# A change to a kernel

A Trainium2 kernel in raw Bass. Each change is traced through the code before it is run; then its result is given, and at the end why.

## The inputs

From the reference program:

~~~python
kernel_name = 'mk_metaformer_d1_conv_nchw1024_568e23'
~~~

The reference program's inputs, by name, type and shape:

~~~text
x: float32 [16, 1024, 12, 16]
L0_conv_cheb: float32 [3, 1024, 1024]
L0_conv_W1: float32 [12]
L0_conv_W2: float32 [16, 12]
L0_conv_W3: float32 [16]
L0_conv_bs: float32 [1, 1024, 1024]
L0_conv_Vs: float32 [1024, 1024]
L0_conv_U1: float32 [1024]
L0_conv_U2: float32 [16, 1024]
L0_conv_U3: float32 [16]
L0_conv_be: float32 [1, 12, 12]
L0_conv_Ve: float32 [12, 12]
L0_conv_Theta: float32 [3, 16, 16]
L0_ffn_W_base: float32 [1024, 1024]
L0_ffn_b_base: float32 [1024]
L0_ffn_gate_W: float32 [10, 1024]
L0_ffn_gate_b: float32 [10]
L0_ffn_lora_down: float32 [10, 4, 1024]
L0_ffn_lora_up: float32 [10, 1024, 4]
~~~

## The kernel

This version passes the check below. Parts that the changes do not touch are left out, as marked.

~~~python
import concourse.bass as bass
from concourse import mybir
from contextlib import ExitStack
B, N, T, F, K = 16, 1024, 12, 16, 3
P = 128
NT = N // P
C = T * F
HC = C // 2
HT = T // 2
KC = K * C
EXP, RANK = 10, 4
GC = EXP + EXP * RANK
# ... lines 13 to 21 left out
def metaformer_program(nc, a, out):
# ... lines 23 to 25 left out
    def wait(eng, sem, value):
        if not (isinstance(value, int) and value <= 0):
            eng.wait_ge(sem, value)
    y_d = nc.dram_tensor("y_scratch", (B, P, NT, 2, KC), f16).ap()
    lr_d = nc.dram_tensor("lr_scratch", (B, 48, 2, N), f16).ap()
    x2_d = nc.dram_tensor("x2_scratch", (B, N, C), f32).ap()
# ... lines 32 to 35 left out
    with root:
# ... lines 37 to 67 left out
        with mid:
            msb, mps, msem = make(mid)
            cheb = msb("cheb", [P, K, NT, N])
            vt = msb("vt_split", [P, 2, NT, N], f16)
            with ExitStack() as st:
# ... lines 73 to 75 left out
                vmax = sb("vmax", [P, NT])
                chmax = sb("chmax", [P, K, NT])
                wmax = sb("wmax", [P, 8])
                wstage = sb("wstage", [P, N])
                gstage = sb("gstage", [P, NT, GC])
                ua = sb("ua", [P, NT, 18])
                uas = sb("uas", [HC, 18])
# ... lines 83 to 85 left out
                thr = sb("thr", [HC, K, F])
# ... lines 87 to 89 left out
                be = sb("be", [T, T])
# ... lines 91 to 93 left out
                xr = sb("xr", [HC, 2, N])
                junk = sb("junk", [HC, N], f16)
                turn = sb("turn", [HC, 2])
                nmean = sb("nmean", [HC, 2])
# ... lines 98 to 102 left out
                rs = sb("rs", [HC, 2])
                nmr = sb("nmr", [HC, 2])
                qt = sb("qt", [HC, 2, 18])
                qs = sb("qs", [HC, 2, 18])
                dg = sb("dg", [HC, 2, F])
                rg = sb("rg", [F, 80])
                xt = sb("xt", [HC, 2, 2, 2, N], f16)
                zt = sb("zt", [T, T])
                tht = sb("tht", [T, T])
                sgt = sb("sgt", [T, 64])
                emx = sb("emx", [T, 1])
                eex = sb("eex", [T, T])
                esm = sb("esm", [T, 1])
                erc = sb("erc", [T, 1])
                et = sb("et", [T, T])
                etr = sb("etr", [T, 2, HT, F])
                er = sb("er", [HC, 2, 16])
                kf = sb("kf", [HC, 2, K, T, F])
                kx = sb("kx", [HC, 2, 2, 2, KC], f16)
                klf = sb("klf", [HC, 2, P])
                kl = sb("kl", [HC, 2, 2, 2, P], f16)
                mh = sb("mh", [112, 2, 512], f16)
                lrt = sb("lrt", [112, N], f16)
                yt = sb("yt", [P, 4, 2, KC], f16)
                p_y = ps("p_y", [P, 2, 2, 512])
                p_t = ps("p_t", [P, 2, 512])
                p_s = ps("p_s", [P, 512])
                p_e = ps("p_e", [P, 512])
                names = ("c uas uasc aA allA pA vs vmax aB allB pB cheb w chmax wmax aC gd allC pC vh vl cp nmean sq newt rs nmr v q qt qs dg rg rgs "
                         "prod zt tanh sg el emx eex erc et etr erep er kf klf kh kl klh kll tr xth xtl lr lrh lrl lrst y yh yl").split()
                s = {n: sem("s1_" + n) for n in names}
                s_x = [sem(f"s1_x{i}") for i in range(2)]
                s_yst = [sem(f"s1_ystore{i}") for i in range(4)]
                def batch_steps(eng, step):
                    step(0, 0, None, 0)
                    step(1, 1, 0, 0)
                    with eng.Fori(1, B // 2 - 1) as d:
                        step(2 * d, 0, 2 * d - 1, d)
                        step(2 * d + 1, 1, 2 * d, d)
                    step(B - 2, 0, B - 3, B // 2 - 1)
                    step(B - 1, 1, B - 2, B // 2 - 1)
                    step(None, 0, B - 1, None)
                with nc.Block() as block:
                    @block.sync
                    def _(sp):
                        sp.dma_start(xf[:, 0], x_b[0]).then_inc(s_x[0], 16)
                        sp.dma_start(ua[:, :, :], a["ua"].rearrange("(t p) c -> p t c", p=P)).then_inc(s["c"], 16)
                        for dst, src in ((ident, "ident"), (lrm, "lrm"), (sel_t, "sel_t"), (sel_u3, "sel_u3"), (sel_f, "sel_f"),
                                         (thr, "thr"), (w2r, "w2r"), (w3r, "w3r"), (iw, "iw"), (be, "be"), (vet, "vet")):
                            d = dst[:, :, :] if len(dst.shape) == 3 else dst[:, :]
                            sp.dma_start(d, a[src]).then_inc(s["c"], 16)
                        sp.dma_start(xf[:, 1], x_b[1]).then_inc(s_x[1], 16)
                        def step(i, par, p, load):
                            if load:
                                sp.wait_ge(s["tr"], 4 * i + 4)
                                sp.dma_start(xf[:, par], x_b[i + 2]).then_inc(s_x[par], 16)
                            if p is not None:
# ... lines 160 to 177 left out
                    @block.gpsimd
                    def _(pool):
                        nc.gpsimd.memset(ones[:, :], 1.0 / N).then_inc(s_rootc, 1)
                        nc.gpsimd.memset(amax[:, :], 0.0).then_inc(s_rootc, 1)
                        nc.gpsimd.memset(klf[:, :, :], 0.0).then_inc(s_rootc, 1)
                        nc.gpsimd.memset(rg[:, :], 0.0).then_inc(s_rootc, 1)
                        nc.gpsimd.memset(sgt[:, :], 0.0).then_inc(s_rootc, 1)
                        pool.wait_ge(s["aA"], 4)
                        nc.gpsimd.partition_all_reduce(am_all[:, 0:4], amax[:, 0:4], P, ABSMAX).then_inc(s["allA"], 1)
                        pool.dma_start(cheb[:, 1], a["vst"].rearrange("(t p) n -> p t n", p=P)).then_inc(s["vs"], 16)
                        for k in (0, 2):
                            pool.dma_start(cheb[:, k], a["cheb"][:, k]).then_inc(s["cheb"], 16)
                        pool.dma_start(gstage[:, :, :], a["gt"].rearrange("(t p) e -> p t e", p=P)).then_inc(s["gd"], 16)
                        pool.dma_start(wstage[:, :], a["wt"][P:2 * P, :]).then_inc(s["w"], 16)
                        def x_low(i, par):
                            pool.wait_ge(s["xth"], 2 * i + 1)
                            nc.gpsimd.tensor_tensor(turn[:, :], rs[:, :], nmr[:, :], ALU.mult)
                            for h in range(2):
                                nc.gpsimd.tensor_scalar(xr[:, h, :], xr[:, h, :], rs[:, h:h + 1], nmr[:, h:h + 1],
                                                        ALU.mult, ALU.add).then_inc(s["v"], 1)
                                pool.wait_ge(s["v"], 2 * i + h + 1)
                                pool.wait_ge(s["xth"], 2 * i + 2)
                                nc.gpsimd.tensor_tensor(xt[:, par, 1, h], xr[:, h, :], xt[:, par, 0, h], ALU.subtract).then_inc(s["xtl"], 1)
                        x_low(0, 0)
                        pool.wait_ge(s["aB"], 1)
                        nc.gpsimd.partition_all_reduce(am_all[:, VS:VS + 1], amax[:, VS:VS + 1], P, ABSMAX).then_inc(s["allB"], 1)
                        x_low(1, 1)
                        pool.wait_ge(s["vl"], NT)
                        pool.dma_start(cheb[:, 1], a["cheb"][:, 1]).then_inc(s["cheb"], 16)
                        with pool.Fori(1, B // 2 - 1) as d:
                            x_low(2 * d, 0)
                            x_low(2 * d + 1, 1)
                            pool.wait_ge(s["wmax"], d)
                            pool.dma_start(wstage[:, :], a["wt"].rearrange("(t p) o -> t p o", p=P)[d + 1]).then_inc(s["w"], 16)
                        x_low(B - 2, 0)
                        x_low(B - 1, 1)
                        pool.wait_ge(s["wmax"], NT - 1)
                        pool.dma_start(wstage[:, :], a["wt"][0:P, :]).then_inc(s["w"], 16)
                        pool.wait_ge(s["aC"], 3)
                        nc.gpsimd.partition_all_reduce(am_all[:, CHEB:8], amax[:, CHEB:8], P, ABSMAX).then_inc(s["allC"], 1)
                    @block.vector
                    def _(dve):
                        def linker(sem_):
                            count = [0]
                            def link(ins):
                                count[0] += 1
                                ins.then_inc(sem_, 1)
                                dve.wait_ge(sem_, count[0])
                            return link
                        def powers(link, lo, hi):
                            link(nc.vector.tensor_scalar(am_all[:, lo:hi], am_all[:, lo:hi], 1e-30, None, ALU.max))
                            link(nc.vector.tensor_scalar(p2[:, lo:hi].bitcast(u32), am_all[:, lo:hi].bitcast(u32), 0x7F800000,
                                                         None, ALU.bitwise_and))
                            link(nc.vector.reciprocal(rp2[:, lo:hi], p2[:, lo:hi]))
                        dve.wait_ge(s["c"], 16 * 12)
                        dve.wait_ge(s_rootc, 5)
                        nc.vector.tensor_reduce(amax[0:HC, THETA:THETA + 1], thr[:, :, :], AX.XY, ALU.max,
                                                apply_absolute_value=True).then_inc(s["aA"], 1)
                        nc.vector.tensor_copy(amax[0:T, W1:W1 + 1], iw[:, 12:13]).then_inc(s["aA"], 1)
                        nc.vector.tensor_reduce(amax[0:HC, W2:W2 + 1], w2r[:, :], AX.X, ALU.max,
                                                apply_absolute_value=True).then_inc(s["aA"], 1)
                        nc.vector.tensor_copy(amax[0:HC, W3:W3 + 1], w3r[:, :]).then_inc(s["aA"], 1)
                        dve.wait_ge(s["uas"], 1)
                        nc.vector.tensor_scalar(uas[:, :], p_s[0:HC, 0:18], float(N), None, ALU.mult).then_inc(s["uasc"], 1)
                        dve.wait_ge(s["allA"], 1)
                        link = linker(s["pA"])
                        powers(link, THETA, W3 + 1)
                        link(nc.vector.tensor_tensor(fac[:, 5:6], p2[:, W1:W1 + 1], p2[:, W2:W2 + 1], ALU.mult))
                        link(nc.vector.tensor_tensor(fac[:, 0:1], fac[:, 5:6], p2[:, W3:W3 + 1], ALU.mult))
                        link(nc.vector.tensor_scalar(lrm[:, :], lrm[:, :], 1.0 / (X_UP * K_UP), None, ALU.mult))
                        link(nc.vector.tensor_scalar(thr[:, :, :], thr[:, :, :], rp2[0:HC, THETA:THETA + 1], None, ALU.mult))
                        link(nc.vector.tensor_scalar(w2r[:, :], w2r[:, :], rp2[0:HC, W2:W2 + 1], None, ALU.mult))
                        link(nc.vector.tensor_scalar(w3r[:, :], w3r[:, :], rp2[0:HC, W3:W3 + 1], None, ALU.mult))
                        link(nc.vector.tensor_scalar(iw[:, 12:13], iw[:, 12:13], rp2[0:T, W1:W1 + 1], None, ALU.mult))
                        def lr_low(p, h):
                            if p is None:
                                return
                            dve.wait_ge(s["lrh"], 2 * p + h + 1)
                            wait(dve, s["lrst"], 32 * p)
                            nc.vector.scalar_tensor_tensor(lrt[:, 512 * h:512 * h + 512], p_t[0:112, h, :], 1.0 / (X_UP * K_UP),
                                                           mh[:, h, :], ALU.mult, ALU.subtract).then_inc(s["lrl"], 1)
                        def y_low(p, t):
                            if p is None:
                                return
                            dve.wait_ge(s["yh"], 8 * p + t + 1)
                            nc.vector.scalar_tensor_tensor(
                                yt[:, t % 4, 1, :].rearrange("p (h c) -> p h c", h=2), p_y[:, t % 2, :, 0:KC // 2],
# ... lines 265 to 271 stand in the diff
                            dve.wait_ge(s["w"], 16 * NT if isinstance(d, int) and d == 0 else 16 * d)
                            nc.vector.tensor_reduce(wmax[:, bass.ts(d, 1)], wstage[:, :], AX.X, ALU.max,
                                                    apply_absolute_value=True).then_inc(s["wmax"], 1)
                        def vs_max(lo, hi):
                            for t in range(lo, hi):
                                if t == 0:
                                    dve.wait_ge(s["vs"], 16)
                                nc.vector.tensor_reduce(vmax[:, t:t + 1], cheb[:, 1, t, :], AX.X, ALU.max,
                                                        apply_absolute_value=True).then_inc(s["vmax"], 1)
                        def vs_scale():
                            dve.wait_ge(s["vmax"], NT)
                            nc.vector.tensor_reduce(amax[:, VS:VS + 1], vmax[:, :], AX.X, ALU.max).then_inc(s["aB"], 1)
                            dve.wait_ge(s["allB"], 1)
                            link = linker(s["pB"])
                            powers(link, VS, VS + 1)
                            link(nc.vector.tensor_scalar(fac[:, 1:2], p2[:, VS:VS + 1], 1.0 / (V_UP * SIG_UP), None, ALU.mult))
                            link(nc.vector.tensor_scalar(fac[:, 4:5], rp2[:, VS:VS + 1], V_UP, None, ALU.mult))
                        def v_low(t):
                            dve.wait_ge(s["vh"], t + 1)
                            nc.vector.scalar_tensor_tensor(vt[:, 1, t, :], cheb[:, 1, t, :], fac[:, 4:5], vt[:, 0, t, :],
                                                           ALU.mult, ALU.subtract).then_inc(s["vl"], 1)
                        def factors(p, pp, meanwhile):
                            dve.wait_ge(s["erep"], p + 1)
                            nc.vector.tensor_copy(er[:, :, :], p_e[0:HC, 64:96].rearrange("p (h u) -> p h u", h=2)).then_inc(s["er"], 1)
                            dve.wait_ge(s["er"], p + 1)
                            wait(dve, s["klh"], p)
                            wait(dve, s["kll"], p)
                            for h in range(2):
                                nc.vector.tensor_scalar(klf[:, h, 0:48], w2r[:, :], er[:, h, 12:13], None, ALU.mult).then_inc(s["klf"], 1)
                            nc.vector.tensor_scalar(klf[:, :, 64:112].rearrange("p h (g u) -> p h g u", g=4),
                                                    er[:, :, 0:12].unsqueeze(2).broadcast_to([HC, 2, 4, T]),
                                                    w3r[:, 0:1], None, ALU.mult).then_inc(s["klf"], 1)
                            wait(dve, s["kh"], p)
                            wait(dve, s["kl"], p)
                            for h in range(2):
                                nc.vector.tensor_tensor(kf[:, h], er[:, h, 0:12].unsqueeze(1).unsqueeze(3).broadcast_to([HC, K, T, F]),
                                                        thr[:, :, :].unsqueeze(2).broadcast_to([HC, K, T, F]), ALU.mult).then_inc(s["kf"], 1)
                            dve.wait_ge(s["klh"], p + 1)
                            nc.vector.scalar_tensor_tensor(kl[:, pp, 1], klf[:, :, :], K_UP, kl[:, pp, 0], ALU.mult,
                                                           ALU.subtract).then_inc(s["kll"], 1)
                            meanwhile()
                            dve.wait_ge(s["kh"], p + 1)
                            nc.vector.scalar_tensor_tensor(kx[:, pp, 1], kf[:, :, :, :, :].rearrange("p h k u o -> p h (k u o)"), K_UP,
                                                           kx[:, pp, 0], ALU.mult, ALU.subtract).then_inc(s["kl"], 1)
                        def step(i, par, p, d):
# ... lines 317 to 330 stand in the diff
                                lr_low(p, 1)
                                y_low(p, 1)
                                w_max(0)
                                cheb_max(0, 0)
                                y_low(p, 2)
                                y_low(p, 3)
                                cheb_max(1, 0)
                                cheb_max(2, 0)
                                for t in range(4, NT):
                                    y_low(p, t)
                                return
                            if later and par == 0:
                                w_max(d)
                            elif later:
                                cheb_max(1, d)
                            dve.wait_ge(s["sq"], 2 * i + 2)
                            newton_rsqrt(dve, ss[:, :], 1.0 / N, nv[:, :], nb[:, :], ng[:, :], nh[:, :], s["newt"],
                                         NEWTON * i, 1e-6)
                            nc.vector.tensor_scalar(rs[:, :], ng[:, :], X_UP, None, ALU.mult).then_inc(s["rs"], 1)
                            dve.wait_ge(s["nmean"], i + 1)
                            for h in range(2):
                                nc.vector.scalar_tensor_tensor(qt[:, h, :], uas[:, :], nmean[:, h:h + 1], p_s[0:HC, 64 * h:64 * h + 18],
                                                               ALU.mult, ALU.add).then_inc(s["qt"], 1)
                            dve.wait_ge(s["rs"], i + 1)
                            nc.vector.tensor_tensor(nmr[:, :], nmean[:, :], rs[:, :], ALU.mult).then_inc(s["nmr"], 1)
                            y_low(p, 0)
                            dve.wait_ge(s["qt"], 2 * i + 2)
                            wait(dve, s["rg"], i)
                            nc.vector.tensor_tensor(qs[:, :, :], qt[:, :, :], ng[:, :].unsqueeze(2).broadcast_to([HC, 2, 18]),
                                                    ALU.mult).then_inc(s["qs"], 1)
                            dve.wait_ge(s["qs"], i + 1)
                            nc.vector.tensor_tensor(dg[:, :, :], sel_f[:, :].unsqueeze(1).broadcast_to([HC, 2, F]),
                                                    qs[:, :, 16:17].broadcast_to([HC, 2, F]), ALU.mult).then_inc(s["dg"], 1)
                            y_low(p, 1)
                            if first:
                                vs_max(0, 4)
                            dve.wait_ge(s["rg"], i + 1)
                            wait(dve, s["prod"], i)
                            nc.vector.tensor_copy(rg[:, 0:32].rearrange("p (a t) -> p a t", a=2)[:, :, 0:T],
                                                  p_e[0:F, 0:32].rearrange("p (a t) -> p a t", a=2)[:, :, 0:T]).then_inc(s["rgs"], 1)
                            y_low(p, 2)
                            dve.wait_ge(s["prod"], i + 1)
                            wait(dve, s["tanh"], i)
                            nc.vector.tensor_tensor(zt[:, :], p_e[0:T, 32:32 + T], be[:, :], ALU.add).then_inc(s["zt"], 1)
                            y_low(p, 3)
                            if first:
                                vs_max(4, NT)
                            dve.wait_ge(s["tanh"], i + 1)
                            wait(dve, s["el"], i)
                            nc.vector.tensor_scalar(sgt[:, 0:T], tht[:, :], 0.5, 0.5, ALU.mult, ALU.add).then_inc(s["sg"], 1)
                            y_low(p, 4)
                            lr_low(p, 0)
                            dve.wait_ge(s["el"], i + 1)
                            wait(dve, s["eex"], i)
                            nc.vector.tensor_reduce(emx[:, :], p_e[0:T, 48:48 + T], AX.X, ALU.max, negate=True).then_inc(s["emx"], 1)
                            if first:
                                vs_scale()
                            dve.wait_ge(s["eex"], i + 1)
                            nc.vector.reciprocal(erc[:, :], esm[:, :]).then_inc(s["erc"], 1)
                            y_low(p, 5)
                            dve.wait_ge(s["erc"], i + 1)
                            nc.vector.tensor_scalar(et[:, :], eex[:, :], erc[:, 0:1], None, ALU.mult).then_inc(s["et"], 1)
                            lr_low(p, 1)
                            dve.wait_ge(s["et"], i + 1)
                            wait(dve, s["erep"], i)
# ... lines 396 to 402 stand in the diff
                        batch_steps(dve, step)
                        dve.wait_ge(s["gd"], 16)
                        nc.vector.tensor_reduce(amax[:, GD:GD + 1], gstage[:, :, :], AX.XY, ALU.max, apply_absolute_value=True).then_inc(s["aC"], 1)
                        dve.wait_ge(s["chmax"], K * NT)
                        nc.vector.tensor_reduce(amax[:, CHEB:CHEB + 1], chmax[:, :, :], AX.XY, ALU.max).then_inc(s["aC"], 1)
                        dve.wait_ge(s["wmax"], 8)
                        nc.vector.tensor_reduce(amax[:, WB:WB + 1], wmax[:, :], AX.X, ALU.max).then_inc(s["aC"], 1)
                        dve.wait_ge(s["allC"], 1)
                        link = linker(s["pC"])
                        powers(link, CHEB, 8)
                        link(nc.vector.tensor_scalar(fac[:, 2:3], rp2[:, CHEB:CHEB + 1], CH_UP, None, ALU.mult))
                        link(nc.vector.scalar_tensor_tensor(fac[:, 3:4], p2[:, CHEB:CHEB + 1], 1.0 / (CH_UP * Y_UP),
                                                            p2[:, THETA:THETA + 1], ALU.mult, ALU.mult))
                    @block.scalar
                    def _(act):
                        def lr_high(p, h):
                            if p is None:
                                return
                            act.wait_ge(s["lr"], 2 * p + h + 1)
                            wait(act, s["lrl"], 2 * p + h - 1)
                            nc.scalar.activation(mh[:, h, :], p_t[0:112, h, :], ACT.Copy, scale=lrm[0:112, 0:1]).then_inc(s["lrh"], 1)
                        def y_high(p, t):
                            if p is None:
                                return
                            act.wait_ge(s["y"], 8 * p + t + 1)
                            wait(act, s_yst[t % 4], 32 * p + 16 * (t // 4))
                            nc.scalar.activation(yt[:, t % 4, 0, :].rearrange("p (h c) -> p h c", h=2),
                                                 p_y[:, t % 2, :, 0:KC // 2], ACT.Copy,
                                                 scale=Y_UP / (X_UP * K_UP)).then_inc(s["yh"], 1)
                        def x_high(par, h):
                            nc.scalar.activation(xt[:, par, 0, h], xr[:, h, :], ACT.Identity, scale=rs[:, h:h + 1],
                                                 bias=nmr[:, h:h + 1]).then_inc(s["xth"], 1)
                        def x_copy(i, r):
                            act.wait_ge(s["tr"], 4 * i + r + 1)
# ... lines 437 to 451 stand in the diff
                                for t in range(1, NT):
                                    y_high(p, t)
                                return
# ... lines 455 to 465 stand in the diff
                                wait(act, s["sq"], 2 * i + h)
                                nc.scalar.activation(junk[:, :], xr[:, h, :], ACT.Square, bias=nmean[:, h:h + 1],
                                                     accum_out=ss[:, h:h + 1]).then_inc(s["sq"], 1)
                            y_high(p, 0)
                            y_high(p, 1)
                            act.wait_ge(s["nmr"], i + 1)
                            wait(act, s["y"], 8 * (i - 1))
                            x_high(par, 0)
                            y_high(p, 2)
                            y_high(p, 3)
                            act.wait_ge(s["zt"], i + 1)
                            wait(act, s["sg"], i)
                            nc.scalar.activation(tht[:, :], zt[:, :], ACT.Tanh, scale=0.5).then_inc(s["tanh"], 1)
                            x_high(par, 1)
                            y_high(p, 4)
                            lr_high(p, 0)
                            act.wait_ge(s["emx"], i + 1)
                            wait(act, s["et"], i)
                            nc.scalar.activation(eex[:, :], p_e[0:T, 48:48 + T], ACT.Exp, bias=emx[:, 0:1],
                                                 accum_out=esm[:, :]).then_inc(s["eex"], 1)
                            y_high(p, 5)
                            lr_high(p, 1)
                            y_high(p, 6)
                            y_high(p, 7)
                            if isinstance(i, int) and i == 1:
                                act.wait_ge(s["pB"], 5)
                                for t in range(NT):
                                    nc.scalar.activation(vt[:, 0, t, :], cheb[:, 1, t, :], ACT.Copy, scale=fac[:, 4:5]).then_inc(s["vh"], 1)
                        act.wait_ge(s["pA"], 10)
                        batch_steps(act, step)
                    @block.tensor
                    def _(pe):
                        def lr(p, pp, h):
                            n = 0
                            for half in range(2):
                                for w, m in ((0, 0), (0, 1), (1, 0)):
                                    last = nc.tensor.matmul(p_t[:, h, :], kl[:, pp, w, half, :], xt[:, pp, m, half, 512 * h:512 * h + 512],
# ... lines 503 to 505 left out
                        def y(p, pp, t):
# ... lines 507 to 510 left out
                            for half in range(2):
                                for w, m in ((0, 0), (0, 1), (1, 0)):
                                    for c in range(2):
                                        last = nc.tensor.matmul(p_y[:, t % 2, c, 0:KC // 2], xt[:, pp, w, half, t * P:(t + 1) * P],
                                                                kx[:, pp, m, half, c * (KC // 2):(c + 1) * (KC // 2)],
# ... lines 516 to 518 left out
                        def transposes(i, par, r):
                            if r >= 2:
                                pe.wait_ge(s["cp"], 4 * i + r - 1)
                            h, q = r // 2, r % 2
                            for t in range(4):
                                last = nc.tensor.transpose(p_t[0:HC, q, t * P:(t + 1) * P],
                                                           xf[:, par, 4 * q + t, h * HC:(h + 1) * HC], ident[:, :])
# ... lines 526 to 533 left out
                        def u_products(n, par, h):
                            if n is None:
                                return
                            for t in range(NT):
                                last = nc.tensor.matmul(p_s[0:HC, 64 * h:64 * h + 18], xf[:, par, t, h * HC:(h + 1) * HC],
# ... lines 539 to 541 left out
                        def step(i, par, p, d):
                            pp = 1 - par
                            following = None if i is None or (isinstance(i, int) and i == B - 1) else i + 1
                            if i is not None:
                                if p is not None:
                                    wait(pe, s["lrl"], 2 * p)
                                for quarter in range(4):
                                    transposes(i, par, quarter)
                            if p is not None:
                                pe.wait_ge(s["kll"], p + 1)
                                pe.wait_ge(s["xtl"], 2 * p + 2)
                                if i is not None:
                                    pe.wait_ge(s["cp"], 4 * i + 3)
                                lr(p, pp, 0)
                                if i is not None:
                                    pe.wait_ge(s["cp"], 4 * i + 4)
                                lr(p, pp, 1)
                            if p is not None:
                                pe.wait_ge(s["kl"], p + 1)
                            for t in range(3):
                                y(p, pp, t)
                            if i is not None:
                                pe.wait_ge(s["dg"], i + 1)
                                wait(pe, s["er"], i)
                                for h in range(2):
                                    nc.tensor.matmul(p_e[0:F, 0:T], qs[:, h, 0:F], sel_u3[:, h, :], start=(h == 0), stop=(h == 1))
                                for h in range(2):
                                    last = nc.tensor.matmul(p_e[0:F, 16:16 + T], dg[:, h, :], sel_t[:, h, :], start=(h == 0), stop=(h == 1))
                                last.then_inc(s["rg"], 1)
                            y(p, pp, 3)
                            if following is not None:
                                pe.wait_ge(s_x[pp], 16 * (d + par) + 16)
                                pe.wait_ge(s["qt"], 2 * i + 2)
                            u_products(following, pp, 0)
                            if i is not None:
                                pe.wait_ge(s["rgs"], i + 1)
                                nc.tensor.matmul(p_e[0:64, 32:32 + T], rg[:, 16:80], rg[:, 0:T], start=True, stop=True).then_inc(s["prod"], 1)
                            y(p, pp, 4)
                            u_products(following, pp, 1)
# ... lines 581 to 583 left out
                            for t in range(5, NT):
                                y(p, pp, t)
# ... lines 586 to 589 left out
                        for t in range(NT):
                            last = nc.tensor.matmul(p_s[0:HC, 0:18], ones[:, 0:HC], ua[:, t, :], start=(t == 0), stop=(t == NT - 1))
                        last.then_inc(s["uas"], 1)
                        pe.wait_ge(s["uasc"], 1)
                        pe.wait_ge(s["pA"], 10)
# ... lines 595 to 598 left out
            with ExitStack() as st:
                sb, ps, sem = make(st)
                bst = sb("bs_tile", [P, 2, NT, P])
                lr = sb("lr", [P, 2, N], f16)
                z = sb("z", [P, NT, P])
                sig = sb("sig", [P, 2, 2, NT, P], f16)
                et2 = sb("e_t", [P, N])
# ... lines 606 to 610 left out
                pk = sb("p_k", [P, K, NT, P])
                pkx = sb("p_split", [P, 2, K, NT, P], f16)
# ... lines 613 to 654 left out
                with nc.Block() as block:
                    @block.sync
                    def _(sp):
# ... lines 658 to 669 left out
                        def slot(b, j, first, last):
                            more = not (isinstance(b, int) and b == B - 1 and j + 2 >= NT)
# ... lines 672 to 674 left out
                            if not (isinstance(b, int) and b == 0 and j < 2):
# ... lines 676 to 684 left out
                            if j == NT - 2 and not (isinstance(b, int) and b == B - 1):
# ... lines 686 to 710 left out
                    def _(dve):
# ... lines 712 to 721 left out
                        def mask(b, j):
                            n = 8 * b + j
                            wait(dve, s_tr, n + 1)
                            for k in range(K):
                                wait(dve, s_pkl, 3 * n - 2 + k)
                                nc.vector.scalar_tensor_tensor(pk[:, k], cheb[:, k, :, j * P:(j + 1) * P], fac[:, 2:3],
# ... lines 728 to 730 left out
                            low(b, j, K - 1)
# ... lines 732 to 764 left out
                    def _(act):
# ... lines 766 to 813 left out
                        for k in range(K):
# ... lines 815 to 817 left out
                    def _(pe):
# ... lines 819 to 846 left out
                        def convolve(b, j, by_k=False):
# ... lines 848 to 851 left out
                            order = [(t, k) for k in range(K) for t in range(NT)] if by_k else [(t, k) for t in range(NT) for k in range(K)]
                            for t, k in order:
# ... lines 854 to 857 left out
                                for w, m in ((0, 0), (0, 1), (1, 0)):
                                    last = nc.tensor.matmul(p_d[:, j % 2, 0:C], pkx[:, w, k, t], yx[:, t, m, k * C:(k + 1) * C],
                                                            start=(t == 0 and k == 0 and w == 0 and m == 0),
                                                            stop=(t == NT - 1 and k == K - 1 and w == 1))
# ... lines 862 to 874 left out
        with ExitStack() as st:
            sb, ps, sem = make(st)
            wst = sb("w_stage", [P, NT, N])
            gst = sb("g_stage", [P, NT, GC])
            wx = sb("w_split", [P, 2, NT, N], f16)
            gx = sb("g_split", [P, 2, NT, GC], f16)
            upt = sb("up", [64, N])
# ... lines 882 to 913 left out
            names = ("c f wh wl gh gl upl x sum mean xc sq sqs var newt z zh zl gate glog top tix tixf dif ex2 den r w1 w2 "
# ... lines 915 to 921 left out
            def z_part(g, h):
                n = 2 if isinstance(g, int) and g == 0 else NT // 2
# ... lines 924 to 932 left out
            with nc.Block() as block:
                @block.sync
                def _(sp):
                    def load_x(g, par, t):
                        sp.dma_start(x3[:, par, t].rearrange("p (q c) -> p q c", q=2), x2_g[g, t]).then_inc(s_x3[par], 16)
# ... lines 938 to 949 left out
                    def step(g, par, pg, load):
                        for t in range(NT):
                            wait(sp, s["oadd"], 8 * pg + t + 1)
                            sp.dma_start(out_g[pg, t], ob[:, t % 4, :].rearrange("p (q c) -> p q c", q=2)).then_inc(s_out[t % 4], 16)
                            if load:
                                load_x(g + 1, 1 - par, t)
# ... lines 956 to 965 left out
                def _(pool):
# ... lines 967 to 970 left out
                    def step(g, par, pg):
                        def add(t):
                            wait(pool, s["oev"], 8 * pg + t + 1)
                            nc.gpsimd.tensor_tensor(ob[:, t % 4, :], ob[:, t % 4, :], x3[:, 1 - par, t, :], ALU.add).then_inc(s["oadd"], 1)
# ... lines 975 to 977 left out
                        if g is not None:
                            wait(pool, s["newt"], NEWTON * g + NEWTON)
                            wait(pool, s["sq"], g + 1)
# ... lines 981 to 989 left out
                def _(dve):
# ... lines 991 to 1010 left out
                    def step(g, par, pg):
                        peeled = isinstance(g, int) and g == 0
                        if g is not None:
                            dve.wait_ge(s_x3[par], 16 * NT * ((g - par) // 2) + 16 * NT if isinstance(g, int) else 8 * NT * (g - par) + 16 * NT)
                            wait(dve, s["mean"], g)
                            nc.vector.tensor_reduce(sums3[:, :], x3[:, par].rearrange("p t c -> p c t"), AX.X, ALU.add).then_inc(s["sum"], 1)
# ... lines 1017 to 1062 left out
                        nc.vector.tensor_tensor(zc[:, :, :], x3[:, par], p_m[:, 0:TOK].unsqueeze(1).broadcast_to([P, NT, TOK]),
# ... lines 1064 to 1066 left out
                        dve.wait_ge(s["sq"], g + 1)
# ... lines 1068 to 1070 left out
                        newton_rsqrt(dve, p_m[:, 0:TOK], 1.0, nv3[:, :], nb3[:, :], ng3[:, :], nh3[:, :], s["newt"], NEWTON * g, 1e-5)
# ... lines 1072 to 1074 left out
                        for h in range(2):
                            dve.wait_ge(s["zh"], 2 * g + h + 1)
                            nc.vector.scalar_tensor_tensor(zx[:, par, 1, 4 * h:4 * h + 4], zc[:, 4 * h:4 * h + 4], Z_UP,
                                                           zx[:, par, 0, 4 * h:4 * h + 4], ALU.mult, ALU.subtract).then_inc(s["zl"], 1)
# ... lines 1079 to 1082 left out
                def _(act):
# ... lines 1084 to 1091 left out
                    def step(g, par, pg):
                        peeled = isinstance(g, int) and g == 0
# ... lines 1094 to 1097 left out
                        def z_high(h):
# ... lines 1099 to 1102 left out
                            nc.scalar.activation(zx[:, par, 0, 4 * h:4 * h + 4], zc[:, 4 * h:4 * h + 4], ACT.Copy, scale=Z_UP).then_inc(s["zh"], 1)
# ... lines 1104 to 1109 left out
                        if g is not None:
                            act.wait_ge(s["xc"], g + 1)
                            wait(act, s["sqs"], g)
                            nc.scalar.activation(sq3[:, :, :], zc[:, :, :], ACT.Square).then_inc(s["sq"], 1)
# ... lines 1114 to 1129 left out
                def _(pe):
                    def step(g, par, pg):
                        def gate():
                            pe.wait_ge(s["zl"], 2 * pg + 2)
                            for q in range(TG):
                                for c in range(NT):
                                    for w, m in ((0, 0), (0, 1), (1, 0)):
                                        last = nc.tensor.matmul(p_g[0:HC, q, 0:GC], zx[:, 1 - par, w, c, q * HC:(q + 1) * HC], gx[:, m, c],
                                                                start=(c == 0 and w == 0 and m == 0), stop=(c == NT - 1 and w == 1))
                            last.then_inc(s["gate"], 1)
                        def base(t):
                            wait(pe, s["oev"], 8 * pg + t - 3)
                            for c in range(NT):
                                for w, m in ((0, 0), (0, 1), (1, 0)):
                                    nc.tensor.matmul(p_o[:, t % 4, 0:TOK], wx[:, w, c, t * P:(t + 1) * P], zx[:, 1 - par, m, c],
# ... lines 1145 to 1148 left out
                        if pg is not None:
                            if isinstance(pg, int) and pg == 0:
                                pe.wait_ge(s["gl"], 1)
                            gate()
                            if isinstance(pg, int) and pg == 0:
# ... lines 1154 to 1182 left out
def kernel(**inputs):
# ... lines 1184 to 1193 left out
    lay = {
        "x": g["x"],
        "cheb": g["cheb"].reshape(K, NT, P, N).transpose(2, 0, 1, 3),
        "bs": g["bs"][0].reshape(NT, P, NT, P).transpose(2, 1, 0, 3),
        "vst": g["Vs"].T,
        "ua": np.concatenate([g["U2"].T, g["U1"][:, None], np.ones((N, 1), f4)], 1),
# ... lines 1200 to 1212 left out
        "gt": np.concatenate([g["gate_W"], g["lora_down"].reshape(EXP * RANK, N)], 0).T,
        "up": np.concatenate([g["lora_up"].transpose(0, 2, 1).reshape(EXP * RANK, N), g["b_base"][None]], 0),
# ... lines 1215 to 1224 left out
    out = nc.dram_tensor("out_0", (B, N, T, F), _mybir.dt.from_np(np.dtype(f4)), kind="ExternalOutput").ap()
# ... lines 1226 to 1228 left out
~~~

## The check

Each version is built for the chip and then run in the instruction-level simulator with its race detector on. The run must end, and the outputs must be finite and agree with the reference within bounds. A version can fail by a data race, a semaphore race, a deadlock, NaN or inf, wrong values, a read of memory that it has not written, or a refusal by the build. The simulator fills memory that was never written with NaN and refuses most reads of bytes that still belong to an earlier tile. The race detector takes semaphore waits and drains, with what follows from them, as order. Queue order serves between TensorE's matmuls and transposes, except in the row-tile case below; on another engine it does not order a compute instruction's write after an earlier compute instruction's read, whatever the distance. It also counts as data races, when nothing orders them, two engines on one PSUM bank and 32-partition quadrant, reads included; two matmuls from different row tiles of one tiling mode into one bank and quadrant; and two Pool instructions in which different Q7 cores both read or both write the same 16 partitions, the cores being counted from each operand's start partition. A wait on an engine's compute instruction covers its earlier compute instructions. Most reads of SBUF or PSUM bytes last written under another tensor's name are refused, padding included.

## Change 1, to the kernel above

~~~diff
--- before.py
+++ after.py
@@ -265,7 +265,7 @@
                                 Y_UP / (X_UP * K_UP), yt[:, t % 4, 0, :].rearrange("p (h c) -> p h c", h=2),
                                 ALU.mult, ALU.subtract).then_inc(s["yl"], 1)
                         def cheb_max(k, d):
-                            dve.wait_ge(s["cheb"], 16 * K)
+                            dve.wait_ge(s["cheb"], 16 * K if k == 1 else 16 * (K - 1))
                             nc.vector.tensor_reduce(chmax[:, k, bass.ts(d, 1)], cheb[:, k, bass.ts(d, 1), :].rearrange("p a n -> p (a n)"),
                                                     AX.X, ALU.max, apply_absolute_value=True).then_inc(s["chmax"], 1)
                         def w_max(d):
@@ -317,14 +317,21 @@
                             first = isinstance(i, int) and i == 0
                             second = isinstance(i, int) and i == 1
                             later = not first and not second and i is not None
-                            if i is not None:
-                                dve.wait_ge(s["q"], i + 1)
-                                wait(dve, s["sq"], 2 * i)
-                                nc.vector.tensor_scalar(nmean[:, :], p_s[0:HC, 0:P]
-                                                        .rearrange("p (h c) -> p h c", h=2)[:, :, 17], -1.0 / N,
-                                                        None, ALU.mult).then_inc(s["nmean"], 1)
+                            def meanwhile():
+                                if i is None or not (isinstance(i, int) and i < 2):
+                                    y_low(p - 1, 7)
+                                if i is not None:
+                                    dve.wait_ge(s["q"], i + 1)
+                                    wait(dve, s["sq"], 2 * i)
+                                    nc.vector.tensor_scalar(nmean[:, :], p_s[0:HC, 0:P]
+                                                            .rearrange("p (h c) -> p h c", h=2)[:, :, 17], -1.0 / N,
+                                                            None, ALU.mult).then_inc(s["nmean"], 1)
+                                if later:
+                                    cheb_max(2 * par, d)
                             if p is not None:
-                                factors(p, 1 - par, lambda: cheb_max(2 * par, d) if later else None)
+                                factors(p, 1 - par, meanwhile)
+                            else:
+                                meanwhile()
                             if i is None:
                                 lr_low(p, 0)
                                 y_low(p, 0)
@@ -396,7 +403,6 @@
                             nc.vector.tensor_copy(etr[:, :, :, :].rearrange("p h t f -> p (h t) f"),
                                                   et[:, :].unsqueeze(2).broadcast_to([T, T, F])).then_inc(s["etr"], 1)
                             y_low(p, 6)
-                            y_low(p, 7)
                             if second:
                                 for t in range(NT):
                                     v_low(t)
@@ -437,15 +443,17 @@
                             h, q = r // 2, r % 2
                             nc.scalar.activation(xr[:, h, 512 * q:512 * q + 512], p_t[0:HC, q, :],
                                                  ACT.Copy).then_inc(s["cp"], 1)
-                        def factors(p, pp):
+                        def kl_high(p, pp):
                             act.wait_ge(s["klf"], 3 * p + 3)
                             nc.scalar.activation(kl[:, pp, 0], klf[:, :, :], ACT.Copy, scale=K_UP).then_inc(s["klh"], 1)
+                        def kx_high(p, pp):
                             act.wait_ge(s["kf"], 2 * p + 2)
                             nc.scalar.activation(kx[:, pp, 0], kf[:, :, :, :, :].rearrange("p h k u o -> p h (k u o)"), ACT.Copy,
                                                  scale=K_UP).then_inc(s["kh"], 1)
                         def step(i, par, p, d):
                             if i is None:
-                                factors(p, 1 - par)
+                                kl_high(p, 1 - par)
+                                kx_high(p, 1 - par)
                                 lr_high(p, 0)
                                 y_high(p, 0)
                                 lr_high(p, 1)
@@ -455,11 +463,13 @@
                             wait(act, s["xtl"], 2 * i - 1)
                             x_copy(i, 0)
                             x_copy(i, 1)
+                            if p is not None:
+                                kl_high(p, 1 - par)
                             wait(act, s["xtl"], 2 * i)
                             x_copy(i, 2)
                             x_copy(i, 3)
                             if p is not None:
-                                factors(p, 1 - par)
+                                kx_high(p, 1 - par)
                             act.wait_ge(s["cp"], 4 * i + 4)
                             act.wait_ge(s["nmean"], i + 1)
                             for h in range(2):
~~~

### Trace

1. The hunks in order.
 - `cheb_max`: the wait on `s["cheb"]` becomes 48 for k == 1 and 32 for k in (0, 2). It touches `cheb`, `chmax`.
 - DVE `step`: the `nmean` write (reads `p_s`, waits `q`, `sq`) moves into `meanwhile()`, between the `kll` and `kl` instructions of `factors`. `y_low(p - 1, 7)` is added ahead of it, `cheb_max(2 * par, d)` comes after.
 - DVE `step` tail: `y_low(p, 7)` is removed.
 - ACT: `factors` is split into `kl_high` and `kx_high`.
 - ACT `step`: `kl_high` runs between `x_copy(i, 1)` and `x_copy(i, 2)`, `kx_high` after `x_copy(i, 3)`. The `i is None` step runs both in the old order.

2. Who raises `s["cheb"]`? Pool issues `for k in (0, 2): pool.dma_start(cheb[:, k], ...).then_inc(s["cheb"], 16)`, then, after `pool.wait_ge(s["vl"], NT)`, `pool.dma_start(cheb[:, 1], a["cheb"][:, 1]).then_inc(s["cheb"], 16)`. The total is 48. The old wait, 48, could be met only by all three. The new wait, 32, is two thirds of the total.

3. Can the third DMA be in flight at the first wait for 32? `later` is first true at i = 2 (d = 1, par = 0), so the first such wait is `cheb_max(0, 1)` inside `meanwhile`. `vl` reaches 8 from the `v_low` loop at the end of DVE step 1 (`second`). Pool issues the k = 1 load once it sees `vl` at 8 and has passed `x_low(1, 1)`. DVE goes from `v_low` straight into step 2. Nothing printed holds the k = 1 load back until DVE has passed its wait for 32.

4. Are the k = 0 and k = 2 loads known complete before the k = 1 load is issued? Pool between them waits on `xth`, `v`, `aB` and `vl`. `aB` comes from DVE after `s["vs"]`, another semaphore and another DMA. No engine waits on `s["cheb"]` before step 2: `cheb_max` is its only printed waiter, and `vs_max`/`v_low` read only `cheb[:, 1]`, under `vs`. So neither load is known complete. All three come from Pool, but the Trainium skill's DMA page says that placing DMAs on one queue does not order their completion, and that DMAs sharing a semaphore can fill the count for one another.

5. The possible sums at 32 are k0 + k2 (intended), k0 + k1, k2 + k1, or partial counts from all three, since each of 16 engines posts +1. With some of k1's counts in the 32, `cheb_max(0, 1)` reads `cheb[:, 0, 1, :]` while the k0 load may still be writing. The wait can be met by different increments. At i = 3 `cheb_max(2, 1)` waits for 32 too. `cheb_max(1, d)`, which waits for 48, first runs at i = 3 after that step's `cheb_max(2, 1)`, so it does not protect the earlier waits.

6. Is any y tile lost or doubled? Step 1 does `y_low(0, 0..6)`. Step 2 has p = 1, so `y_low(p - 1, 7)` is batch 0, tile 7, waiting `yh` >= 8. A middle trip, i = 2d with p = 2d - 1, handles batch 2d - 2 and waits 8(2d - 2) + 8. At i = 15 it handles batch 13. At i None, p = 15, it handles batch 14, and the closing loop handles 15. Steps 0 and 1 skip it through `i < 2`, so `None - 1` is never formed. The count order of `yl` stays 8p + t.

7. Does the delayed y tile form a cycle? It needs `yh` of `y_high(p - 1, 7)`, which ACT runs in step i - 1 from PE work of step i - 1. DVE then gives `kl` p + 1 after `meanwhile`, and PE starts y(p, 0) only after `kl`. Thus the `p_y[:, 1]` reader comes before PE's y(p, 1), through `pe.wait_ge(s["kl"], p + 1)`, whatever the left-out lines in `y` add. The slot `yt[:, 3]` is reused by `y_high(p, 3)`, which waits `s_yst[3]` at 32p, the second store of the previous batch. The store's own wait is left out.

8. Does SP stall? Its store of tile 7 now ends after DVE's `meanwhile` of the next step, and then the load of `x_b[i + 2]` is issued in that step. PE needs that batch one step later, at `pe.wait_ge(s_x[pp], ...)`. No cycle appears.

9. Is `nmean` safe later? The read of `p_s` follows `q` >= i + 1, given by PE in step i - 1. PE's next write to `p_s` follows `qt` >= 2i + 2, and those DVE instructions come after `nmean`. The overwrite of `nmean` follows `sq` >= 2i for ACT; for DVE's own readers, `qs` and `dg` work of step i - 1 was waited for, `dve.wait_ge(s["qs"], i + 1)` covering the earlier `qt` and `nmr`. ACT waits `nmean` after `kx_high`, while DVE writes it before waiting `kh`, so neither holds the other.

10. Does `kl_high` between copies block? It needs `klf` 3p + 3, which DVE gives after `erep` p + 1 (PE step i - 1), `klh` p and `kll` p. PE's transposes r >= 2 wait `cp` 4i + r - 1, met by copies 0 and 1 ahead of `kl_high`. The old reader of `kl[:, pp]`, PE's `lr` of batch p - 2, precedes the transposes behind `tr` 4i + 2. The DVE reader of `kl[:, pp, 0]` precedes `klf`. For `kx_high`, `kf` 2p + 2 is given before DVE waits on `klh`. No cycle.

11. Weighing: the moved y tile, `nmean` and the ACT split all appear ordered. The wait for 32 on `s["cheb"]` is not: three Pool loads, 48 counts, none known complete when the third is issued, and the wait is open to all of them. The consequence is also an unordered read of `cheb[:, 0]` against its load, but the ambiguous wait is the root and would be met first. The values in a simulated run would likely be right, since the early loads have long landed. The forecast is a semaphore race at the first `cheb_max(0, 1)`.

Verdict before the run: it fails with a semaphore race (chance of passing: 14 in 100).

### Result

The version failed with a semaphore race.

~~~text
SemaphoreRace: DVE (I-11156) waits for semaphore $112 s1_cheb >= 32, which can be met by Pool (I-360) (incremented it to 16), Pool (I-361) (incremented it to 32) and also by Pool (I-361) (incremented it to 32), Pool (I-387) (incremented it to 48): on hardware the wait may pass after either.
~~~

## Trying a fix

Steps 4 and 5 found it: I-360 and I-361 are the k = 0 and k = 2 loads, I-387 the k = 1 load, all on `s["cheb"]`. The repair can order I-387 after the first 32 counts; one Pool wait does that, keeping the new threshold.

~~~diff
--- before.py
+++ after.py
@@ -204,4 +204,5 @@
                         x_low(1, 1)
                         pool.wait_ge(s["vl"], NT)
+                        pool.wait_ge(s["cheb"], 16 * (K - 1))
                         pool.dma_start(cheb[:, 1], a["cheb"][:, 1]).then_inc(s["cheb"], 16)
                         with pool.Fori(1, B // 2 - 1) as d:
~~~

At Pool's new wait only two loads have been issued, so 32 means both have landed. The third load's increment then follows the counted ones, and both DVE waits for 32 guard `cheb[:, 0]` and `cheb[:, 2]`. The wait for 48 still needs all three. The two loads need nothing later, so no cycle arises. The remaining risk is a fault hidden until now in the moved tile 7 or the ACT split, where left-out lines matter. Chance of passing: 86 in 100.

The patched version passed the check.

The run confirms that one Pool wait for 32 before the third load is enough for the check; the patched version was not run on a chip. It cures the fault and keeps the lower DVE threshold. It gives up the freedom of the `cheb[:, 1]` load, and of Pool's work behind it, to go ahead while an early load is unfinished. A separate semaphore for that load would avoid this.

## Why change 1 failed

The rule is the detector's: an increment that a wait did not count is safe when it is ordered after the wait, or after the increments that the wait counted; here the third load's was ordered after neither. The Trainium skill's DMA page supports it: DMAs in flight on one semaphore can fill the count for one another. Before the change, the threshold `16 * K` was the full total, so no load could be missing.

A chip could read `cheb[:, 0]` before its load has landed, giving a wrong maximum; not run, and unlikely in time.

The trace in hindsight. The verdict before the run was right. Steps 2 to 5 decided it.

Step 7 left open the store's own wait, which is not printed, and step 10 leaned on left-out increments of `tr`. The patched version keeps the moved `y_low`, `nmean` and the ACT split, so the check accepts those orders. The unordered read of `cheb[:, 0]` goes with the fault.

To carry over. When a wait on a semaphore shared by several DMAs asks for less than their total, check that the remaining DMAs cannot be issued until the wanted ones are known complete; otherwise make their issuer wait for that, or give them a semaphore of their own.
